# A change to a kernel

A Trainium2 kernel in Tile for eight cores. Each change is traced through the code before it is run; then its result is given, and at the end why.

## The inputs

From the reference program:

~~~python
kernel_name = 'mk_prb_d1_jaxref_r8_2d1c0c'
~~~

The reference program's inputs, by name, type and shape, before any split over the cores:

~~~text
L0_attn_x: bfloat16 [32, 256, 128]
L0_attn_wq: bfloat16 [16, 128, 8]
L0_attn_bq: bfloat16 [16, 1, 8]
L0_attn_wk: bfloat16 [16, 128, 8]
L0_attn_bk: bfloat16 [16, 1, 8]
L0_attn_wv: bfloat16 [16, 128, 8]
L0_attn_bv: bfloat16 [16, 1, 8]
L0_attn_wo: bfloat16 [128, 128]
L0_attn_bo: bfloat16 [128]
L0_ffn_W_r: bfloat16 [128, 128]
L0_ffn_W_k: bfloat16 [128, 128]
L0_ffn_W_v: bfloat16 [128, 128]
L0_ffn_mu_r: bfloat16 [128]
L0_ffn_mu_k: bfloat16 [128]
~~~

## The kernel

This version passes the check below.

~~~python
import numpy as np
import concourse.bass as bass
from concourse import mybir
from concourse.libnrt import (
    PhysicalAddress,
    get_dma_mask_from_physical,
    logical_to_physical_core_id,
)
F32 = mybir.dt.float32
BF16 = mybir.dt.bfloat16
ACT = mybir.ActivationFunctionType
ALU = mybir.AluOpType
ENG = mybir.EngineType
B, S, C, H, E = 4, 256, 128, 16, 8
EPS = 1e-5
SCALE = 1.0 / float(np.sqrt(E))
UNIT = 3
def input_shard_spec():
    return {"L0_attn_x": (("core_a", "core_b", "hbm"), None, None)}
def kernel(tc, ins, outs):
    nc = tc.nc
    out = outs[0]
    V, G, A, T, SY = nc.vector, nc.gpsimd, nc.scalar, nc.tensor, nc.sync
    const = tc.alloc_tile_pool(name="const", bufs=1)
    work = tc.alloc_tile_pool(name="work", bufs=1)
    ppool = tc.alloc_tile_pool(name="ppool", bufs=4)
    ps_s = tc.alloc_tile_pool(name="ps_s", bufs=2, space=bass.MemoryType.PSUM)
    ps_av = tc.alloc_tile_pool(name="ps_av", bufs=1, space=bass.MemoryType.PSUM)
    ps_m = tc.alloc_tile_pool(name="ps_m", bufs=1, space=bass.MemoryType.PSUM)
    def ct(shape, dt, name):
        return const.tile(shape, dt, name=name)
    x_sb = [ct([128, 2, C], BF16, f"x{b}") for b in range(B)]
    xv = ins["L0_attn_x"].rearrange("b (p j) c -> b p j c", j=2)
    w = {}
    SY.dma_start(out=x_sb[0][:], in_=xv[0])
    for n, eng in (("wk", A), ("wq", SY), ("wv", A)):
        w[n] = ct([128, H, E], BF16, n)
        eng.dma_start(out=w[n][:], in_=ins["L0_attn_" + n].rearrange("h d e -> d h e"))
    bias = {}
    for n in ("bk", "bq", "bv"):
        bias[n] = ct([128, 1], BF16, n)
        G.dma_start(out=bias[n][:], in_=ins["L0_attn_" + n].rearrange("h o e -> (h e) o"))
    for b in range(1, B):
        SY.dma_start(out=x_sb[b][:], in_=xv[b])
    raw = {}
    for n, k in (("wr", "L0_ffn_W_r"), ("wkf", "L0_ffn_W_k"), ("wvf", "L0_ffn_W_v"), ("wo", "L0_attn_wo")):
        raw[n] = ct([128, 128], BF16, "raw_" + n)
        SY.dma_start(out=raw[n][:], in_=ins[k][:, :])
    mu = {}
    for n, k in (("r", "L0_ffn_mu_r"), ("k", "L0_ffn_mu_k")):
        mu[n] = ct([128, 1], BF16, "mu" + n)
        G.dma_start(out=mu[n][:], in_=ins[k].rearrange("(c o) -> c o", o=1))
    bo_row = ct([1, 128], BF16, "bo_row")
    G.dma_start(out=bo_row[:], in_=ins["L0_attn_bo"].rearrange("(o c) -> o c", o=1))
    ident = ct([128, 128], BF16, "ident")
    G.memset(ident[:], 0.0)
    G.affine_select(out=ident[:], in_=ident[:], compare_op=ALU.not_equal, fill=1.0,
                    base=0, pattern=[[-1, 128]], channel_multiplier=1)
    pat = np.zeros((128, 4), np.float32)
    for p in range(128):
        pat[p, (p % 32) // 8] = 1.0
    mask = ct([128, 4], F32, "mask")
    mh = nc.inline_tensor(pat)
    G.dma_start(out=mask[:], in_=mh[:, :])
    ones_row = ct([1, 128], BF16, "ones_row")
    V.memset(ones_row[:], 1.0)
    mhalf = ct([128, 2], F32, "mhalf")
    V.memset(mhalf[:], -0.5)
    xnT = [ct([128, 2, 130], BF16, f"xnT{b}") for b in range(B)]
    vaug = [ct([128, 2, H, E + 1], BF16, f"vaug{b}") for b in range(B)]
    for b in range(B):
        G.memset(xnT[b][:, 1, 0:2], 0.0)
        G.memset(vaug[b][:, :, :, E:E + 1], 1.0)
    def cur(b, j):
        return xnT[b][:, j, 2:130]
    def prev(b, j):
        return xnT[b][:, 0, 2:130] if j else xnT[b][:, 1, 1:129]
    def both(b):
        return xnT[b][:, :, 2:130]
    def misc(shape, dt=F32):
        return ps_m.tile(shape, dt, name="misc", tag="misc")
    rstd = [ct([128, 2], F32, f"rstd{b}") for b in range(B)]
    mv = [ct([128, 2, 2], F32, f"mv{b}") for b in range(B)]
    def layernorm(b):
        st = work.tile([128, 2, 6], F32, name=f"st{b}")
        for j in range(2):
            V.bn_stats(out=st[:, j, :], in_=x_sb[b][:, j, :])
            V.bn_aggr(out=mv[b][:, j, :], in_=st[:, j, :])
        ve = work.tile([128, 2], F32, name=f"ve{b}")
        V.tensor_scalar(out=ve[:], in0=mv[b][:, :, 1], scalar1=EPS, scalar2=None, op0=ALU.add)
        G.tensor_tensor(out=rstd[b][:], in0=ve[:], in1=mhalf[:], op=ALU.pow)
        xn = work.tile([128, 2, C], BF16, name=f"xn{b}")
        for j in range(2):
            V.tensor_scalar(out=xn[:, j, :], in0=x_sb[b][:, j, :], scalar1=mv[b][:, j, 0:1],
                            scalar2=rstd[b][:, j:j + 1], op0=ALU.subtract, op1=ALU.mult)
        xp = misc([128, 2, 128], BF16)
        for j in range(2):
            T.transpose(xp[:, j, :], xn[:, j, :], ident[:])
        V.tensor_copy(out=both(b), in_=xp[:])
    qT, kT, qm = {}, {}, {}
    def qkv(b):
        ps = misc([128, 256])
        T.matmul(ps[:], w["wq"][:].rearrange("c h e -> c (h e)"), both(b), start=True, stop=True)
        qT[b] = work.tile([128, 256], BF16, name=f"qT{b}")
        V.tensor_scalar(out=qT[b][:], in0=ps[:], scalar1=bias["bq"][:], scalar2=None, op0=ALU.add)
        qm[b] = work.tile([128, 4, 256], BF16, name=f"qm{b}")
        for i in range(4):
            (V if b == 0 else G).tensor_scalar(out=qm[b][:, i, :], in0=qT[b][:], scalar1=mask[:, i:i + 1], scalar2=None, op0=ALU.mult)
        ps = misc([128, 256])
        T.matmul(ps[:], w["wk"][:].rearrange("c h e -> c (h e)"), both(b), start=True, stop=True)
        kT[b] = work.tile([128, 256], BF16, name=f"kT{b}")
        V.tensor_scalar(out=kT[b][:], in0=ps[:], scalar1=bias["bk"][:], scalar2=None, op0=ALU.add)
        ps = misc([128, 2, 128])
        for j in range(2):
            T.matmul(ps[:, j, :], cur(b, j), w["wv"][:].rearrange("c h e -> c (h e)"), start=True, stop=True)
        V.tensor_copy(out=vaug[b][:, :, :, 0:E], in_=ps[:].rearrange("p j (h e) -> p j h e", e=E))
    wT = {}
    def weights():
        omu = {}
        for n in ("r", "k"):
            omu[n] = ct([128, 1], F32, "omu" + n)
            V.tensor_scalar(out=omu[n][:], in0=mu[n][:], scalar1=-1.0, scalar2=1.0, op0=ALU.mult, op1=ALU.add)
        for n in ("wr", "wkf", "wvf", "wo"):
            ps = misc([128, 128], BF16)
            T.transpose(ps[:], raw[n][:], ident[:])
            if n in ("wr", "wkf"):
                k = "r" if n == "wr" else "k"
                wT[n, 0] = ct([128, 128], BF16, n + "T0")
                wT[n, 1] = ct([128, 128], BF16, n + "T1")
                V.tensor_scalar(out=wT[n, 0][:], in0=ps[:], scalar1=mu[k][:], scalar2=None, op0=ALU.mult)
                V.tensor_scalar(out=wT[n, 1][:], in0=ps[:], scalar1=omu[k][:], scalar2=None, op0=ALU.mult)
            else:
                wT[n] = ct([128, 128], BF16, n + "T")
                V.tensor_scalar(out=wT[n][:], in0=ps[:], scalar1=0.5 if n == "wvf" else 1.0, scalar2=None, op0=ALU.mult)
        ps = misc([1, 128])
        T.matmul(ps[:], bias["bv"][:], wT["wo"][:], start=True, stop=True)
        bor = ct([1, 128], BF16, "bor")
        V.tensor_tensor(out=bor[:], in0=ps[:], in1=bo_row[:], op=ALU.add)
        ps = misc([128, 128])
        T.matmul(ps[:], ones_row[:], bor[:], start=True, stop=True)
        boB = ct([128, 128], F32, "boB")
        V.tensor_copy(out=boB[:], in_=ps[:])
        wT["boB"] = boB
    base = {}
    def ffn(b):
        ps = misc([128, 2, 128])
        for j in range(2):
            T.matmul(ps[:, j, :], cur(b, j), wT["wr", 0][:], start=True, stop=False)
            T.matmul(ps[:, j, :], prev(b, j), wT["wr", 1][:], start=False, stop=True)
        th = work.tile([128, 2, 128], BF16, name=f"th{b}")
        A.activation(th[:], ps[:], ACT.Tanh, scale=0.5)
        ps = misc([128, 2, 128])
        for j in range(2):
            T.matmul(ps[:, j, :], wT["wkf", 0][:], cur(b, j), start=True, stop=False)
            T.matmul(ps[:, j, :], wT["wkf", 1][:], prev(b, j), start=False, stop=True)
        kr = work.tile([128, 2, 128], BF16, name=f"kr{b}")
        V.tensor_scalar(out=kr[:], in0=ps[:], scalar1=0.0, scalar2=None, op0=ALU.max)
        ka = work.tile([128, 2, 128], BF16, name=f"ka{b}")
        V.tensor_tensor(out=ka[:], in0=kr[:], in1=kr[:], op=ALU.mult)
        ps = misc([128, 2, 128])
        for j in range(2):
            T.matmul(ps[:, j, :], ka[:, j, :], wT["wvf"][:], start=True, stop=True)
        t1 = work.tile([128, 2, 128], F32, name=f"t1{b}")
        V.scalar_tensor_tensor(out=t1[:], in0=th[:], scalar=1.0, in1=ps[:], op0=ALU.add, op1=ALU.mult)
        xb = work.tile([128, 2, 128], F32, name=f"xb{b}")
        for j in range(2):
            G.tensor_tensor(out=xb[:, j, :], in0=x_sb[b][:, j, :], in1=wT["boB"][:], op=ALU.add)
        base[b] = work.tile([128, 2, 128], F32, name=f"base{b}")
        G.tensor_tensor(out=base[b][:], in0=t1[:], in1=xb[:], op=ALU.add)
    ob = [ct([128, 2, 128], BF16, f"ob{b}") for b in range(B)]
    def finish_batch(b, av):
        rden = work.tile([128, 2, H, 1], F32, name=f"rden{b}")
        V.reciprocal(out=rden[:], in_=av[:, :, :, E:E + 1])
        att = work.tile([128, 2, H, E], BF16, name=f"att{b}")
        V.tensor_tensor(out=att[:], in0=av[:, :, :, 0:E], in1=rden[:].broadcast_to([128, 2, H, E]), op=ALU.mult)
        ps = misc([128, 2, 128], BF16)
        for j in range(2):
            T.transpose(ps[:, j, :], att[:, j, :, :].rearrange("p h e -> p (h e)"), ident[:])
        attT = work.tile([128, 2, 128], BF16, name=f"attT{b}")
        V.tensor_copy(out=attT[:], in_=ps[:])
        ps = misc([128, 2, 128])
        for j in range(2):
            T.matmul(ps[:, j, :], attT[:, j, :], wT["wo"][:], start=True, stop=True)
        V.tensor_tensor(out=ob[b][:], in0=ps[:], in1=base[b][:], op=ALU.add)
    seq = [(b, 4 * j + i) for b in range(B) for i in range(4) for j in range(4)]
    units = [seq[k:k + UNIT] for k in range(0, len(seq), UNIT)]
    avs = {}
    def scores(u):
        sp = ps_s.tile([128, UNIT, 512], F32, name="sp", tag="sp")
        for tt in range(2):
            for n, (b, h) in enumerate(u):
                g, i = h // 4, h % 4
                T.matmul(sp[:, n, tt * 256:(tt + 1) * 256], kT[b][32 * g:32 * g + 32, tt * 128:(tt + 1) * 128],
                         qm[b][32 * g:32 * g + 32, i, :], start=True, stop=True, tile_position=(32 * g, 0))
        pt = ppool.tile([128, UNIT, 512], BF16, name="pt", tag="pt")
        n = len(u)
        A.activation(pt[:, 0:n, :], sp[:, 0:n, :], ACT.Exp, scale=SCALE)
        return pt
    def values(u, pt):
        for n, (b, h) in enumerate(u):
            if b not in avs:
                avs[b] = ps_av.tile([128, 2, H, E + 1], F32, name="av", tag="av")
            for st in range(2):
                for tt in range(2):
                    T.matmul(avs[b][:, st, h, :], pt[:, n, tt * 256 + st * 128: tt * 256 + st * 128 + 128],
                             vaug[b][:, tt, h, :], start=(tt == 0), stop=(tt == 1))
            if h == H - 1:
                finish_batch(b, avs[b])
    layernorm(0)
    qkv(0)
    extra = [lambda: layernorm(1), lambda: qkv(1), weights, lambda: ffn(0),
             lambda: layernorm(2), lambda: qkv(2), lambda: ffn(1), lambda: layernorm(3),
             lambda: qkv(3), lambda: ffn(2), lambda: ffn(3)]
    pts = {}
    for k, u in enumerate(units):
        if extra:
            if u[-1][0] not in kT:
                while u[-1][0] not in kT:
                    extra.pop(0)()
        pts[k] = scores(u)
        if extra:
            extra.pop(0)()
        if k >= 1:
            values(units[k - 1], pts[k - 1])
    values(units[-1], pts[len(units) - 1])
    every = [ct([128, 8, 256], BF16, f"every{b}") for b in range(B)]
    ov = out.rearrange("(r b) (p j) d -> b p r (j d)", b=B, j=2)
    with tc.collective(replica_groups=[list(range(8))], shared_outs=[e[:] for e in every], sems=B) as cc:
        for arm in tc.SwitchCoreId([ENG.Pool, ENG.SP]):
            rank = arm.logical % 8
            first = arm.logical - rank
            def phys(r):
                return logical_to_physical_core_id(first + r, arm.node_id_4, trn_type="TRN2")
            if rank == 0:
                cc.wait_entry_barrier(synchronizes=[e[:] for e in every])
                total = sum(bin(get_dma_mask_from_physical(phys(r), phys(0))).count("1") for r in range(1, 8))
                for b in range(B):
                    SY.dma_start(out=ov[b][:, 0, :], in_=ob[b][:].rearrange("p j d -> p (j d)"))
                    cc.wait_inc(cc.sems[b], total, acquire=[every[b][:]])
                    SY.dma_start(out=ov[b][:, 1:8, :], in_=every[b][:, 1:8, :])
            else:
                pa = PhysicalAddress.from_phys(phys(0), node_id=arm.node_id_4)
                for b in range(B):
                    cc.remote_dma(every[b][:, rank, :], ob[b][:].rearrange("p j d -> p (j d)"),
                                  remote_sem=cc.sems[b], pid=pa.pnc, routing_id=pa.rid,
                                  dma_engine_mask=get_dma_mask_from_physical(phys(rank), phys(0)))
    for p in (ps_m, ps_av, ps_s, ppool, work, const):
        p.release()
~~~

## The check

Each version is built for the chip and then run in the instruction-level simulator with its race detector on. The run must end, and the outputs must be finite and agree with the reference within bounds. A version can fail by a data race, a semaphore race, a deadlock, NaN or inf, wrong values, a read of memory that it has not written, or a refusal by the build. The simulator fills memory that was never written with NaN and refuses most reads of bytes that still belong to an earlier tile. Tile gives a tile its slot at its first write; tiles of one tag take their slots in the order in which the code first writes them, while other ready work may be reordered; a deadlock over slots is found when the kernel is built.

## Change 1, to the kernel above

~~~diff
--- before.py
+++ after.py
@@ -23,7 +23,7 @@
     V, G, A, T, SY = nc.vector, nc.gpsimd, nc.scalar, nc.tensor, nc.sync
     const = tc.alloc_tile_pool(name="const", bufs=1)
     work = tc.alloc_tile_pool(name="work", bufs=1)
-    ppool = tc.alloc_tile_pool(name="ppool", bufs=4)
+    ppool = tc.alloc_tile_pool(name="ppool", bufs=6)
     ps_s = tc.alloc_tile_pool(name="ps_s", bufs=2, space=bass.MemoryType.PSUM)
     ps_av = tc.alloc_tile_pool(name="ps_av", bufs=1, space=bass.MemoryType.PSUM)
     ps_m = tc.alloc_tile_pool(name="ps_m", bufs=1, space=bass.MemoryType.PSUM)
@@ -31,46 +31,60 @@
         return const.tile(shape, dt, name=name)
     x_sb = [ct([128, 2, C], BF16, f"x{b}") for b in range(B)]
     xv = ins["L0_attn_x"].rearrange("b (p j) c -> b p j c", j=2)
-    w = {}
-    SY.dma_start(out=x_sb[0][:], in_=xv[0])
-    for n, eng in (("wk", A), ("wq", SY), ("wv", A)):
+    w, bias, raw, mu = {}, {}, {}, {}
+    def load_x(eng, b):
+        eng.dma_start(out=x_sb[b][:], in_=xv[b])
+    def load_w(eng, n):
         w[n] = ct([128, H, E], BF16, n)
         eng.dma_start(out=w[n][:], in_=ins["L0_attn_" + n].rearrange("h d e -> d h e"))
-    bias = {}
-    for n in ("bk", "bq", "bv"):
+    def load_bias(eng, n):
         bias[n] = ct([128, 1], BF16, n)
-        G.dma_start(out=bias[n][:], in_=ins["L0_attn_" + n].rearrange("h o e -> (h e) o"))
-    for b in range(1, B):
-        SY.dma_start(out=x_sb[b][:], in_=xv[b])
-    raw = {}
-    for n, k in (("wr", "L0_ffn_W_r"), ("wkf", "L0_ffn_W_k"), ("wvf", "L0_ffn_W_v"), ("wo", "L0_attn_wo")):
+        eng.dma_start(out=bias[n][:], in_=ins["L0_attn_" + n].rearrange("h o e -> (h e) o"))
+    def load_raw(eng, n, k):
         raw[n] = ct([128, 128], BF16, "raw_" + n)
-        SY.dma_start(out=raw[n][:], in_=ins[k][:, :])
-    mu = {}
-    for n, k in (("r", "L0_ffn_mu_r"), ("k", "L0_ffn_mu_k")):
+        eng.dma_start(out=raw[n][:], in_=ins[k][:, :])
+    def load_mu(eng, n):
         mu[n] = ct([128, 1], BF16, "mu" + n)
-        G.dma_start(out=mu[n][:], in_=ins[k].rearrange("(c o) -> c o", o=1))
-    bo_row = ct([1, 128], BF16, "bo_row")
-    G.dma_start(out=bo_row[:], in_=ins["L0_attn_bo"].rearrange("(o c) -> o c", o=1))
-    ident = ct([128, 128], BF16, "ident")
-    G.memset(ident[:], 0.0)
-    G.affine_select(out=ident[:], in_=ident[:], compare_op=ALU.not_equal, fill=1.0,
-                    base=0, pattern=[[-1, 128]], channel_multiplier=1)
+        eng.dma_start(out=mu[n][:], in_=ins["L0_ffn_mu_" + n].rearrange("(c o) -> c o", o=1))
     pat = np.zeros((128, 4), np.float32)
     for p in range(128):
         pat[p, (p % 32) // 8] = 1.0
     mask = ct([128, 4], F32, "mask")
     mh = nc.inline_tensor(pat)
-    G.dma_start(out=mask[:], in_=mh[:, :])
+    bo_row = ct([1, 128], BF16, "bo_row")
+    load_x(SY, 0)
+    load_w(A, "wk")
+    load_w(SY, "wq")
+    load_bias(A, "bk")
+    SY.dma_start(out=mask[:], in_=mh[:, :])
+    load_bias(SY, "bq")
+    load_x(SY, 1)
+    load_w(SY, "wv")
+    load_bias(SY, "bv")
+    load_raw(SY, "wo", "L0_attn_wo")
+    load_raw(SY, "wr", "L0_ffn_W_r")
+    load_raw(SY, "wkf", "L0_ffn_W_k")
+    load_raw(SY, "wvf", "L0_ffn_W_v")
+    load_mu(SY, "r")
+    load_mu(SY, "k")
+    SY.dma_start(out=bo_row[:], in_=ins["L0_attn_bo"].rearrange("(o c) -> o c", o=1))
+    load_x(SY, 2)
+    load_x(SY, 3)
+    ident = ct([128, 128], BF16, "ident")
+    G.memset(ident[:], 0.0)
+    G.affine_select(out=ident[:], in_=ident[:], compare_op=ALU.not_equal, fill=1.0,
+                    base=0, pattern=[[-1, 128]], channel_multiplier=1)
+    mhalf = ct([128, 2], F32, "mhalf")
+    V.memset(mhalf[:], -0.5)
     ones_row = ct([1, 128], BF16, "ones_row")
     V.memset(ones_row[:], 1.0)
-    mhalf = ct([128, 2], F32, "mhalf")
-    V.memset(mhalf[:], -0.5)
+    warm = ct([1, 2], F32, "warm")
+    A.activation(warm[:], mhalf[0:1, :], ACT.Exp)
     xnT = [ct([128, 2, 130], BF16, f"xnT{b}") for b in range(B)]
     vaug = [ct([128, 2, H, E + 1], BF16, f"vaug{b}") for b in range(B)]
     for b in range(B):
-        G.memset(xnT[b][:, 1, 0:2], 0.0)
-        G.memset(vaug[b][:, :, :, E:E + 1], 1.0)
+        V.memset(xnT[b][:, 1, 0:2], 0.0)
+        V.memset(vaug[b][:, :, :, E:E + 1], 1.0)
     def cur(b, j):
         return xnT[b][:, j, 2:130]
     def prev(b, j):
@@ -79,153 +93,244 @@
         return xnT[b][:, :, 2:130]
     def misc(shape, dt=F32):
         return ps_m.tile(shape, dt, name="misc", tag="misc")
-    rstd = [ct([128, 2], F32, f"rstd{b}") for b in range(B)]
-    mv = [ct([128, 2, 2], F32, f"mv{b}") for b in range(B)]
-    def layernorm(b):
+    xns = {}
+    def ln(b):
+        eng = V if b == 0 else G
         st = work.tile([128, 2, 6], F32, name=f"st{b}")
+        mv = work.tile([128, 2, 2], F32, name=f"mv{b}")
         for j in range(2):
             V.bn_stats(out=st[:, j, :], in_=x_sb[b][:, j, :])
-            V.bn_aggr(out=mv[b][:, j, :], in_=st[:, j, :])
+        for j in range(2):
+            V.bn_aggr(out=mv[:, j, :], in_=st[:, j, :])
         ve = work.tile([128, 2], F32, name=f"ve{b}")
-        V.tensor_scalar(out=ve[:], in0=mv[b][:, :, 1], scalar1=EPS, scalar2=None, op0=ALU.add)
-        G.tensor_tensor(out=rstd[b][:], in0=ve[:], in1=mhalf[:], op=ALU.pow)
-        xn = work.tile([128, 2, C], BF16, name=f"xn{b}")
-        for j in range(2):
-            V.tensor_scalar(out=xn[:, j, :], in0=x_sb[b][:, j, :], scalar1=mv[b][:, j, 0:1],
-                            scalar2=rstd[b][:, j:j + 1], op0=ALU.subtract, op1=ALU.mult)
+        V.tensor_scalar(out=ve[:], in0=mv[:, :, 1], scalar1=EPS, scalar2=None, op0=ALU.add)
+        rstd = work.tile([128, 2], F32, name=f"rstd{b}")
+        G.tensor_tensor(out=rstd[:], in0=ve[:], in1=mhalf[:], op=ALU.pow)
+        xn = xns[b] = work.tile([128, 2, C], BF16, name=f"xn{b}")
+        for j in range(2):
+            eng.tensor_scalar(out=xn[:, j, :], in0=x_sb[b][:, j, :], scalar1=mv[:, j, 0:1],
+                              scalar2=rstd[:, j:j + 1], op0=ALU.subtract, op1=ALU.mult)
+    def xT(b):
         xp = misc([128, 2, 128], BF16)
         for j in range(2):
-            T.transpose(xp[:, j, :], xn[:, j, :], ident[:])
+            T.transpose(xp[:, j, :], xns[b][:, j, :], ident[:])
         V.tensor_copy(out=both(b), in_=xp[:])
     qT, kT, qm = {}, {}, {}
-    def qkv(b):
-        ps = misc([128, 256])
-        T.matmul(ps[:], w["wq"][:].rearrange("c h e -> c (h e)"), both(b), start=True, stop=True)
+    def flat(n):
+        return w[n][:].rearrange("c h e -> c (h e)")
+    def qk(b):
+        ps = misc([128, 2, 256])
+        T.matmul(ps[:, 0, :], flat("wk"), both(b), start=True, stop=True)
+        T.matmul(ps[:, 1, :], flat("wq"), both(b), start=True, stop=True)
+        kT[b] = work.tile([128, 256], BF16, name=f"kT{b}")
         qT[b] = work.tile([128, 256], BF16, name=f"qT{b}")
-        V.tensor_scalar(out=qT[b][:], in0=ps[:], scalar1=bias["bq"][:], scalar2=None, op0=ALU.add)
         qm[b] = work.tile([128, 4, 256], BF16, name=f"qm{b}")
-        for i in range(4):
-            (V if b == 0 else G).tensor_scalar(out=qm[b][:, i, :], in0=qT[b][:], scalar1=mask[:, i:i + 1], scalar2=None, op0=ALU.mult)
-        ps = misc([128, 256])
-        T.matmul(ps[:], w["wk"][:].rearrange("c h e -> c (h e)"), both(b), start=True, stop=True)
-        kT[b] = work.tile([128, 256], BF16, name=f"kT{b}")
-        V.tensor_scalar(out=kT[b][:], in0=ps[:], scalar1=bias["bk"][:], scalar2=None, op0=ALU.add)
-        ps = misc([128, 2, 128])
-        for j in range(2):
-            T.matmul(ps[:, j, :], cur(b, j), w["wv"][:].rearrange("c h e -> c (h e)"), start=True, stop=True)
-        V.tensor_copy(out=vaug[b][:, :, :, 0:E], in_=ps[:].rearrange("p j (h e) -> p j h e", e=E))
+        if b == 0:
+            A.activation(kT[b][:], ps[:, 0, :], ACT.Identity, bias=bias["bk"][:])
+            V.tensor_scalar(out=qm[b][:, 0, :], in0=ps[:, 1, :], scalar1=bias["bq"][:],
+                            scalar2=mask[:, 0:1], op0=ALU.add, op1=ALU.mult)
+        else:
+            V.tensor_scalar(out=kT[b][:], in0=ps[:, 0, :], scalar1=bias["bk"][:], scalar2=None, op0=ALU.add)
+        V.tensor_scalar(out=qT[b][:], in0=ps[:, 1, :], scalar1=bias["bq"][:], scalar2=None, op0=ALU.add)
+        for i in range(1 if b == 0 else 0, 4):
+            V.tensor_scalar(out=qm[b][:, i, :], in0=qT[b][:], scalar1=mask[:, i:i + 1], scalar2=None, op0=ALU.mult)
+    th = {}
+    def v_r(b, v=True, r=True):
+        ps = misc([128, 2, 2, 128])
+        if v:
+            for j in range(2):
+                T.matmul(ps[:, 0, j, :], cur(b, j), flat("wv"), start=True, stop=True)
+            V.tensor_copy(out=vaug[b][:, :, :, 0:E], in_=ps[:, 0, :, :].rearrange("p j (h e) -> p j h e", e=E))
+        if r:
+            for j in range(2):
+                T.matmul(ps[:, 1, j, :], cur(b, j), wT["wr", 0][:], start=True, stop=False)
+                T.matmul(ps[:, 1, j, :], prev(b, j), wT["wr", 1][:], start=False, stop=True)
+            th[b] = work.tile([128, 2, 128], BF16, name=f"th{b}")
+            A.activation(th[b][:], ps[:, 1, :, :], ACT.Tanh, scale=0.5)
     wT = {}
     def weights():
         omu = {}
         for n in ("r", "k"):
             omu[n] = ct([128, 1], F32, "omu" + n)
             V.tensor_scalar(out=omu[n][:], in0=mu[n][:], scalar1=-1.0, scalar2=1.0, op0=ALU.mult, op1=ALU.add)
-        for n in ("wr", "wkf", "wvf", "wo"):
-            ps = misc([128, 128], BF16)
-            T.transpose(ps[:], raw[n][:], ident[:])
+        ps = misc([128, 4, 128], BF16)
+        names = ("wr", "wkf", "wvf", "wo")
+        for c, n in enumerate(names):
+            T.transpose(ps[:, c, :], raw[n][:], ident[:])
+        for c, n in enumerate(names):
             if n in ("wr", "wkf"):
                 k = "r" if n == "wr" else "k"
                 wT[n, 0] = ct([128, 128], BF16, n + "T0")
                 wT[n, 1] = ct([128, 128], BF16, n + "T1")
-                V.tensor_scalar(out=wT[n, 0][:], in0=ps[:], scalar1=mu[k][:], scalar2=None, op0=ALU.mult)
-                V.tensor_scalar(out=wT[n, 1][:], in0=ps[:], scalar1=omu[k][:], scalar2=None, op0=ALU.mult)
+                V.tensor_scalar(out=wT[n, 0][:], in0=ps[:, c, :], scalar1=mu[k][:], scalar2=None, op0=ALU.mult)
+                V.tensor_scalar(out=wT[n, 1][:], in0=ps[:, c, :], scalar1=omu[k][:], scalar2=None, op0=ALU.mult)
             else:
                 wT[n] = ct([128, 128], BF16, n + "T")
-                V.tensor_scalar(out=wT[n][:], in0=ps[:], scalar1=0.5 if n == "wvf" else 1.0, scalar2=None, op0=ALU.mult)
+                V.tensor_scalar(out=wT[n][:], in0=ps[:, c, :], scalar1=0.5 if n == "wvf" else 1.0,
+                                scalar2=None, op0=ALU.mult)
+    xbs = {}
+    def bo_1():
         ps = misc([1, 128])
         T.matmul(ps[:], bias["bv"][:], wT["wo"][:], start=True, stop=True)
-        bor = ct([1, 128], BF16, "bor")
-        V.tensor_tensor(out=bor[:], in0=ps[:], in1=bo_row[:], op=ALU.add)
+        wT["bor"] = ct([1, 128], BF16, "bor")
+        V.tensor_tensor(out=wT["bor"][:], in0=ps[:], in1=bo_row[:], op=ALU.add)
+    def bo_2():
         ps = misc([128, 128])
-        T.matmul(ps[:], ones_row[:], bor[:], start=True, stop=True)
+        T.matmul(ps[:], ones_row[:], wT["bor"][:], start=True, stop=True)
         boB = ct([128, 128], F32, "boB")
         V.tensor_copy(out=boB[:], in_=ps[:])
         wT["boB"] = boB
+        for b in range(B):
+            xbs[b] = work.tile([128, 2, 128], F32, name=f"xb{b}")
+    def xb(b):
+        for j in range(2):
+            G.tensor_tensor(out=xbs[b][:, j, :], in0=x_sb[b][:, j, :], in1=wT["boB"][:], op=ALU.add)
+    kas = {}
     base = {}
-    def ffn(b):
-        ps = misc([128, 2, 128])
-        for j in range(2):
-            T.matmul(ps[:, j, :], cur(b, j), wT["wr", 0][:], start=True, stop=False)
-            T.matmul(ps[:, j, :], prev(b, j), wT["wr", 1][:], start=False, stop=True)
-        th = work.tile([128, 2, 128], BF16, name=f"th{b}")
-        A.activation(th[:], ps[:], ACT.Tanh, scale=0.5)
+    def kf(b):
         ps = misc([128, 2, 128])
         for j in range(2):
             T.matmul(ps[:, j, :], wT["wkf", 0][:], cur(b, j), start=True, stop=False)
             T.matmul(ps[:, j, :], wT["wkf", 1][:], prev(b, j), start=False, stop=True)
         kr = work.tile([128, 2, 128], BF16, name=f"kr{b}")
         V.tensor_scalar(out=kr[:], in0=ps[:], scalar1=0.0, scalar2=None, op0=ALU.max)
-        ka = work.tile([128, 2, 128], BF16, name=f"ka{b}")
-        V.tensor_tensor(out=ka[:], in0=kr[:], in1=kr[:], op=ALU.mult)
+        kas[b] = work.tile([128, 2, 128], BF16, name=f"ka{b}")
+        V.tensor_tensor(out=kas[b][:], in0=kr[:], in1=kr[:], op=ALU.mult)
+    def kv(b):
         ps = misc([128, 2, 128])
         for j in range(2):
-            T.matmul(ps[:, j, :], ka[:, j, :], wT["wvf"][:], start=True, stop=True)
+            T.matmul(ps[:, j, :], kas[b][:, j, :], wT["wvf"][:], start=True, stop=True)
         t1 = work.tile([128, 2, 128], F32, name=f"t1{b}")
-        V.scalar_tensor_tensor(out=t1[:], in0=th[:], scalar=1.0, in1=ps[:], op0=ALU.add, op1=ALU.mult)
-        xb = work.tile([128, 2, 128], F32, name=f"xb{b}")
-        for j in range(2):
-            G.tensor_tensor(out=xb[:, j, :], in0=x_sb[b][:, j, :], in1=wT["boB"][:], op=ALU.add)
+        V.scalar_tensor_tensor(out=t1[:], in0=th[b][:], scalar=1.0, in1=ps[:], op0=ALU.add, op1=ALU.mult)
         base[b] = work.tile([128, 2, 128], F32, name=f"base{b}")
-        G.tensor_tensor(out=base[b][:], in0=t1[:], in1=xb[:], op=ALU.add)
-    ob = [ct([128, 2, 128], BF16, f"ob{b}") for b in range(B)]
-    def finish_batch(b, av):
-        rden = work.tile([128, 2, H, 1], F32, name=f"rden{b}")
-        V.reciprocal(out=rden[:], in_=av[:, :, :, E:E + 1])
-        att = work.tile([128, 2, H, E], BF16, name=f"att{b}")
-        V.tensor_tensor(out=att[:], in0=av[:, :, :, 0:E], in1=rden[:].broadcast_to([128, 2, H, E]), op=ALU.mult)
-        ps = misc([128, 2, 128], BF16)
-        for j in range(2):
-            T.transpose(ps[:, j, :], att[:, j, :, :].rearrange("p h e -> p (h e)"), ident[:])
-        attT = work.tile([128, 2, 128], BF16, name=f"attT{b}")
-        V.tensor_copy(out=attT[:], in_=ps[:])
-        ps = misc([128, 2, 128])
-        for j in range(2):
-            T.matmul(ps[:, j, :], attT[:, j, :], wT["wo"][:], start=True, stop=True)
-        V.tensor_tensor(out=ob[b][:], in0=ps[:], in1=base[b][:], op=ALU.add)
-    seq = [(b, 4 * j + i) for b in range(B) for i in range(4) for j in range(4)]
-    units = [seq[k:k + UNIT] for k in range(0, len(seq), UNIT)]
-    avs = {}
+        xb(b)
+        G.tensor_tensor(out=base[b][:], in0=t1[:], in1=xbs[b][:], op=ALU.add)
+    obs = [[ct([128, 2, 128], BF16, f"ob{b}")] for b in range(B - 1)]
+    obs.append([ct([128, 1, 128], BF16, f"ob{B - 1}_{j}") for j in range(2)])
+    atts, attTs = {}, {}
+    for b in range(B):
+        for j in range(2):
+            atts[b, j] = ct([128, H, E], BF16, f"att{b}{j}")
+    def norm(b, j, av, h0=0, h1=H):
+        n = h1 - h0
+        rden = work.tile([128, n, 1], F32, name=f"rden{b}{j}{h0}")
+        V.reciprocal(out=rden[:], in_=av[:, :, E:E + 1])
+        V.tensor_tensor(out=atts[b, j][:, h0:h1, :], in0=av[:, :, 0:E], in1=rden[:].broadcast_to([128, n, E]), op=ALU.mult)
+    def attT(b, js=(0, 1)):
+        ps = misc([128, len(js), 128], BF16)
+        for n, j in enumerate(js):
+            T.transpose(ps[:, n, :], atts[b, j][:].rearrange("p h e -> p (h e)"), ident[:])
+        attTs[b, js] = work.tile([128, len(js), 128], BF16, name=f"attT{b}{js[0]}")
+        V.tensor_copy(out=attTs[b, js][:], in_=ps[:])
+    def oproj(b, js=(0, 1)):
+        ps = misc([128, len(js), 128])
+        for n, j in enumerate(js):
+            T.matmul(ps[:, n, :], attTs[b, js][:, n, :], wT["wo"][:], start=True, stop=True)
+        dst = obs[b][0] if b < B - 1 else obs[b][js[0]]
+        V.tensor_tensor(out=dst[:], in0=ps[:], in1=base[b][:, js[0]:js[-1] + 1, :], op=ALU.add)
+    banks = [(b, (4 * g + i,), (0, 1)) for b in range(B - 1) for i in range(4) for g in range(4)]
+    banks += [(B - 1, (4 * g + i, 4 * g + i + 1), (st,)) for st in range(2) for i in (0, 2) for g in range(4)]
+    units = [banks[k:k + UNIT] for k in range(0, len(banks), UNIT)]
+    K = len(units)
+    def parts(bank):
+        b, hs, sts = bank
+        n = 128 * len(sts)
+        return [(h, tt, (2 * c + tt) * n, n) for c, h in enumerate(hs) for tt in range(2)]
     def scores(u):
         sp = ps_s.tile([128, UNIT, 512], F32, name="sp", tag="sp")
-        for tt in range(2):
-            for n, (b, h) in enumerate(u):
-                g, i = h // 4, h % 4
-                T.matmul(sp[:, n, tt * 256:(tt + 1) * 256], kT[b][32 * g:32 * g + 32, tt * 128:(tt + 1) * 128],
-                         qm[b][32 * g:32 * g + 32, i, :], start=True, stop=True, tile_position=(32 * g, 0))
+        work_list = [[(n, bk) + p for p in parts(bk)] for n, bk in enumerate(u)]
+        for r in range(max(len(x) for x in work_list)):
+            for lst in work_list:
+                if r < len(lst):
+                    n, (b, hs, sts), h, tt, off, cols = lst[r]
+                    g, i = h // 4, h % 4
+                    T.matmul(sp[:, n, off:off + cols], kT[b][32 * g:32 * g + 32, tt * 128:(tt + 1) * 128],
+                             qm[b][32 * g:32 * g + 32, i, sts[0] * 128:sts[0] * 128 + cols],
+                             start=True, stop=True, tile_position=(32 * g, 0))
         pt = ppool.tile([128, UNIT, 512], BF16, name="pt", tag="pt")
         n = len(u)
         A.activation(pt[:, 0:n, :], sp[:, 0:n, :], ACT.Exp, scale=SCALE)
         return pt
-    def values(u, pt):
-        for n, (b, h) in enumerate(u):
+    avs = {}
+    def av_bank(n, bank, pt, dst=None):
+        b, hs, sts = bank
+        if dst is None:
             if b not in avs:
                 avs[b] = ps_av.tile([128, 2, H, E + 1], F32, name="av", tag="av")
-            for st in range(2):
-                for tt in range(2):
-                    T.matmul(avs[b][:, st, h, :], pt[:, n, tt * 256 + st * 128: tt * 256 + st * 128 + 128],
-                             vaug[b][:, tt, h, :], start=(tt == 0), stop=(tt == 1))
-            if h == H - 1:
-                finish_batch(b, avs[b])
-    layernorm(0)
-    qkv(0)
-    extra = [lambda: layernorm(1), lambda: qkv(1), weights, lambda: ffn(0),
-             lambda: layernorm(2), lambda: qkv(2), lambda: ffn(1), lambda: layernorm(3),
-             lambda: qkv(3), lambda: ffn(2), lambda: ffn(3)]
-    pts = {}
-    for k, u in enumerate(units):
-        if extra:
-            if u[-1][0] not in kT:
-                while u[-1][0] not in kT:
-                    extra.pop(0)()
-        pts[k] = scores(u)
-        if extra:
-            extra.pop(0)()
-        if k >= 1:
-            values(units[k - 1], pts[k - 1])
-    values(units[-1], pts[len(units) - 1])
-    every = [ct([128, 8, 256], BF16, f"every{b}") for b in range(B)]
+        for h, tt, off, cols in parts(bank):
+            if tt:
+                continue
+            for c, st in enumerate(sts):
+                for t in range(2):
+                    o = off + t * cols + c * 128
+                    T.matmul(avs[b][:, st, h, :] if dst is None else dst[:, h - hs[0], :],
+                             pt[:, n, o:o + 128], vaug[b][:, t, h, :], start=(t == 0), stop=(t == 1))
+    plan = {
+        0: [lambda: v_r(0, r=False)],
+        1: [weights],
+        2: [lambda: xT(1), bo_1],
+        3: [lambda: qk(1), bo_2],
+        4: [lambda: v_r(1), lambda: v_r(0, v=False)],
+        5: [lambda: xT(2), lambda: kf(0)],
+        6: [lambda: qk(2), lambda: kv(0)],
+        7: [lambda: v_r(2), lambda: kf(1)],
+        8: [lambda: xT(3), lambda: attT(0)],
+        9: [lambda: qk(3), lambda: kv(1)],
+        10: [lambda: v_r(3), lambda: kf(2)],
+        11: [lambda: kv(2)],
+        12: [lambda: oproj(0)],
+        13: [lambda: attT(1), lambda: kf(3)],
+        14: [lambda: oproj(1)],
+        15: [lambda: kv(3)],
+        18: [lambda: attT(2)],
+        19: [lambda: oproj(2)],
+    }
+    lns = {0: 1, 4: 2, 7: 3}
+    pend = []
+    def values(limit_batch):
+        done = []
+        while pend and pend[0][1][0] <= limit_batch:
+            n, bank, pt = pend.pop(0)
+            av_bank(n, bank, pt)
+            done.append(bank)
+        return done
+    with tc.manual_schedule(engines={ENG.PE, ENG.Activation}):
+        ln(0)
+        xT(0)
+        qk(0)
+        pts = {}
+        for k in range(K):
+            pts[k] = scores(units[k])
+            if k in lns:
+                ln(lns[k])
+            todo = plan.get(k, [])
+            for f in todo[:1]:
+                f()
+            if k >= 2:
+                pend += [(n, bk, pts[k - 2]) for n, bk in enumerate(units[k - 2])]
+                first = pend[0][1][0]
+                done = values(first)
+                if done[-1] == banks[16 * first + 15]:
+                    for j in range(2):
+                        norm(first, j, avs[first][:, j, :, :])
+                elif done[-1][0] == B - 1 and any(d == banks[16 * (B - 1) + 7] for d in done):
+                    norm(B - 1, 0, avs[B - 1][:, 0, :, :])
+            for f in todo[1:]:
+                f()
+        pend += [(n, bk, pts[K - 2]) for n, bk in enumerate(units[K - 2])]
+        values(B - 1)
+        norm(B - 1, 1, avs[B - 1][:, 1, 0:H - 2, :], 0, H - 2)
+        attT(B - 1, (0,))
+        oproj(B - 1, (0,))
+        lst = misc([128, 2, E + 1])
+        av_bank(0, units[K - 1][0], pts[K - 1], dst=lst)
+        norm(B - 1, 1, lst, H - 2, H)
+        attT(B - 1, (1,))
+        oproj(B - 1, (1,))
+    pieces = [(b, 0, 2) for b in range(B - 1)] + [(B - 1, 0, 1), (B - 1, 1, 1)]
+    every = [ct([128, 8, 128 * nj], BF16, f"every{n}") for n, (b, j, nj) in enumerate(pieces)]
     ov = out.rearrange("(r b) (p j) d -> b p r (j d)", b=B, j=2)
-    with tc.collective(replica_groups=[list(range(8))], shared_outs=[e[:] for e in every], sems=B) as cc:
+    with tc.collective(replica_groups=[list(range(8))], shared_outs=[e[:] for e in every], sems=len(pieces)) as cc:
         for arm in tc.SwitchCoreId([ENG.Pool, ENG.SP]):
             rank = arm.logical % 8
             first = arm.logical - rank
@@ -234,15 +339,16 @@
             if rank == 0:
                 cc.wait_entry_barrier(synchronizes=[e[:] for e in every])
                 total = sum(bin(get_dma_mask_from_physical(phys(r), phys(0))).count("1") for r in range(1, 8))
-                for b in range(B):
-                    SY.dma_start(out=ov[b][:, 0, :], in_=ob[b][:].rearrange("p j d -> p (j d)"))
-                    cc.wait_inc(cc.sems[b], total, acquire=[every[b][:]])
-                    SY.dma_start(out=ov[b][:, 1:8, :], in_=every[b][:, 1:8, :])
+                for n, (b, j, nj) in enumerate(pieces):
+                    cols = slice(j * 128, (j + nj) * 128)
+                    SY.dma_start(out=ov[b][:, 0, cols], in_=obs[b][j][:].rearrange("p j d -> p (j d)"))
+                    cc.wait_inc(cc.sems[n], total, acquire=[every[n][:]])
+                    SY.dma_start(out=ov[b][:, 1:8, cols], in_=every[n][:, 1:8, :])
             else:
                 pa = PhysicalAddress.from_phys(phys(0), node_id=arm.node_id_4)
-                for b in range(B):
-                    cc.remote_dma(every[b][:, rank, :], ob[b][:].rearrange("p j d -> p (j d)"),
-                                  remote_sem=cc.sems[b], pid=pa.pnc, routing_id=pa.rid,
+                for n, (b, j, nj) in enumerate(pieces):
+                    cc.remote_dma(every[n][:, rank, :], obs[b][j][:].rearrange("p j d -> p (j d)"),
+                                  remote_sem=cc.sems[n], pid=pa.pnc, routing_id=pa.rid,
                                   dma_engine_mask=get_dma_mask_from_physical(phys(rank), phys(0)))
     for p in (ps_m, ps_av, ps_s, ppool, work, const):
         p.release()
~~~

### Trace

1. Hunks, in order.
 - `ppool` goes from 4 to 6 bufs.
 - Loads become helpers. Biases, `mu`, `bo_row` and `mask` move from `G` to `A`/`SY`, and a `warm` activation is added.
 - The `xnT`/`vaug` memsets move from `G` to `V`.
 - `layernorm` splits into `ln` and `xT`. `qkv` splits into `qk` and `v_r`, with packed `misc` tiles. A batch-0 path is new, using `ACT.Identity` and a two-scalar `tensor_scalar`.
 - `weights` packs four transposes. `bo_1`, `bo_2`, `xb`, `kf`, `kv`, `norm`, `attT` and `oproj` replace `ffn` and `finish_batch`.
 - `banks`, `parts`, `plan` and `pend` replace the old loop, under `manual_schedule` for PE and Activation.
 - The collective has five pieces instead of four.

2. PSUM space. `sp` is [128, 3, 512] F32, 3 banks, times 2 bufs = 6. `av` is 2·16·9·4 = 1152 bytes, one bank. The largest `misc` is 2·256·4 = 2·2·128·4 = 2048 bytes, one bank. The total is 8 of 8, so it fits. `ppool` grows by 2·3072 bytes per partition, which is small.

3. Score banks. For b < 3, `parts` gives offsets 0 and 256 with 256 columns. For b = 3, two heads and one `st` give offsets 0, 128, 256 and 384 with 128 columns. Could two row tiles write one bank? The heads of a batch-3 bank are `4 * g + i, 4 * g + i + 1` with i in (0, 2), so both have the same g and the same `tile_position`. Within one unit, different g values sit in different `n`, hence different banks. Within a unit this is closed by the definition of `banks`.

4. Value offsets. `o = off + t * cols + c * 128`: for b = 0, t = 1, st = 1 it is 0 + 256 + 128 = 384, matching scores at tt = 1, query half 1. For b = 3, second head, t = 1: 256 + 128 = 384, matching (2·1+1)·128. Each accumulation pair is issued back to back, so a later `start=True` clears bits only after a finished group.

5. Loop trips. There are 64 banks, so K = 22, and unit 21 holds only bank 63.
 - k = 2 consumes unit 0, after `v_r(0, r=False)` at k = 0.
 - k = 7 adds banks 15, 16, 17 and pops only 15; `done[-1] == banks[15]`, so `norm(0, ...)` runs. Banks 16 and 17 wait until k = 8, when `avs[1]` is first written.
 - k = 12 pops 30 and 31, `norm(1)`. k = 17 pops 45 to 47, `norm(2)`.
 - k = 20 pops 54, 55, 56. `done` contains bank 55, so `norm(3, 0)` runs through the `elif`; heads for st = 0 are complete.
 - After the loop, unit 20 (60 to 62) completes st = 1 for heads 0 to 13. Bank 63 is heads 14 and 15, written to `lst`.
 The slice `0:H - 2` therefore matches exactly what `avs[3]` holds.

6. Producers before readers in `plan`. `xT(1)` at 2 follows `ln(1)` at 0; `xT(2)` at 5 follows `ln(2)` at 4; `xT(3)` at 8 follows `ln(3)` at 7. `qk(1)`, `qk(2)`, `qk(3)` at 3, 6, 9 precede units 5, 10, 16. `kv(0)` at 6 follows `th[0]` at 4 and `kf(0)` at 5. `oproj(0)` at 12 follows `attT(0)` at 8 and `kv(0)` at 6; `oproj(2)` at 19 follows `kv(2)` at 11. `xbs` is made by `bo_2` at 3. No read precedes its writer.

7. Could the fixed PE and Activation order deadlock on the single `misc` or `av` slot? Each `misc` tile's readers (Vector instructions, or Tanh/Identity directly after) need only earlier values. `avs[1]` waits for `norm(0)`, which needs only earlier matmuls. `pt` of unit k is consumed by k + 3 at the latest, within 6 slots. No cycle is visible.

8. Collective. `pieces` has five entries, `sems=len(pieces)` matches, and each piece waits on its own semaphore with `total`. `obs[3][j]` is [128, 1, 128], and `every[3]` and `every[4]` are [128, 8, 128], so shapes agree with `cols`.

9. Loads moved off `G`. Casting DMAs need the GpSimd queue. Are the biases bf16 in DRAM? The `x` and weight loads into BF16 tiles already ran on `SY`/`A`, and the printed inputs give the biases as bfloat16, so the moved bias loads do not cast.

10. New operands in `qk(0)`. `A.activation(kT[b][:], ps[:, 0, :], ACT.Identity, bias=bias["bk"][:])` takes a BF16 per-partition bias; the Trainium skill permits pointer biases and does not say which dtypes ScalarE takes.
 Next: `V.tensor_scalar(out=qm[b][:, 0, :], in0=ps[:, 1, :], scalar1=bias["bq"][:], scalar2=mask[:, 0:1], op0=ALU.add, op1=ALU.mult)`. Here `bias[n] = ct([128, 1], BF16, n)` and `mask = ct([128, 4], F32, "mask")`, so the two pointer scalars are BF16 and F32. In the Trainium skill's page on DVE scalar operands, the engine holds one dtype register for both pointer scalars, so two in one instruction have to share a dtype. This instruction cannot be encoded as written.

11. Is it new, and is it reached? The old kernel added `bq` with `scalar2=None` and multiplied by `mask` separately. Its only pair of pointer scalars was `mv` with `rstd`, both F32; in `ln` that pair is still F32. The mixed instruction is in the `b == 0` branch, and `qk(0)` is always called. No line casts `bq` to F32.

12. Weighing. Scheduling, indices, PSUM banks and the collective all trace clean. The certain defect is the mixed-dtype scalar pair, met while instructions are built, before any run. The moved bias loads and the BF16 Identity bias would fall at the same stage if they were faults. Had the builder no check for the pair, one scalar would be read with the wrong dtype or the simulator would let it pass; refusal is the likelier result. The forecast is a refusal by the build.

Verdict before the run: the build refuses it (chance of passing: 24 in 100).

### Result

The version was refused by the build.

~~~text
AssertionError: Scalar1 (dt.bfloat16) and Scalar2 (dt.float32) are both pointer scalars; the engine reads both at one dtype (imm_dtype) — match their dtypes or pass one as a literal.
~~~

## Trying a fix

Step 10 found this fault. The message's Scalar1, dt.bfloat16, is `bias["bq"][:]`, and its Scalar2, dt.float32, is `mask[:, 0:1]`, both in the `b == 0` branch of `qk`. A repair can give the pair one dtype; an F32 copy of `bq` does so and leaves `mask` and the fused instruction alone.

~~~diff
--- before.py
+++ after.py
@@ -128,5 +128,7 @@
         if b == 0:
             A.activation(kT[b][:], ps[:, 0, :], ACT.Identity, bias=bias["bk"][:])
-            V.tensor_scalar(out=qm[b][:, 0, :], in0=ps[:, 1, :], scalar1=bias["bq"][:],
+            bqf = ct([128, 1], F32, "bqf")
+            V.tensor_copy(out=bqf[:], in_=bias["bq"][:])
+            V.tensor_scalar(out=qm[b][:, 0, :], in0=ps[:, 1, :], scalar1=bqf[:],
                             scalar2=mask[:, 0:1], op0=ALU.add, op1=ALU.mult)
         else:
~~~

Both pointer scalars become F32, and widening BF16 to F32 is exact, so `qm[0]` keeps its values. The copy costs four bytes per partition, runs on Vector, outside the manually scheduled engines, and waits only for the `bq` load. The other pair, `mv` with `rstd`, is F32 already, on `G` as well. What remains is what the refusal may have hidden: the BF16 bias of the Identity activation, normalisation on `G`, and the fixed PE order over the single `misc` slot. A pass is likelier than not. Chance of passing: 66 in 100.

The patched version passed the check.

The run confirms that the dtype pair was the only fault the check found; the patched version was not run on a chip. The patch cures the fault and keeps the fused add and multiply, at the price of one small Vector copy before it. The forecast's "costs four bytes per partition" counts only the data: the tile's room is padded to 32 bytes. No other printed pair of pointer scalars mixes dtypes.

## Why change 1 failed

The deciding rule is in the Trainium skill's page on DVE scalar operands: the engine has one dtype register for both pointer scalars, so two in one instruction must share a dtype.

The passing kernel was protected by splitting the work. It added `bias["bq"]` with `scalar2=None` and multiplied by `mask[:, i:i + 1]` in another instruction, so each had one pointer scalar.

On a chip. The build refuses this version, so no program exists and nothing reaches a chip.

The trace in hindsight. The forecast was right, and by the true cause. Step 10 decided it, by setting the two declared dtypes beside the rule. Step 11 showed that the pair is new and always reached.

One phrase in step 1 is false: `bo_1` and `bo_2` do not replace `ffn` or `finish_batch`. They take over lines that stood at the end of the old `weights`. Nothing rested on it. The counts recomputed from the code hold: 8 PSUM banks, 64 score banks, K = 22, norms at k = 7, 12, 17 and 20.

The patched version keeps the moved bias loads and the BF16 `bias` of `ACT.Identity`, and it passed. The doubt left open in step 10 is thereby settled for this check.

To carry over. When a change gives one Vector instruction two per-partition pointer scalars, for instance by fusing two `tensor_scalar` steps, compare the dtypes declared for both tiles. An operand that was legal alone with `scalar2=None` may not be legal beside the other.
